# A change to a kernel

A Trainium2 kernel in raw Bass. Each change is traced through the code before it is run; then its result is given, and at the end why.

## The inputs

From the reference program:

~~~python
kernel_name = 'mk_gnn_resnorm_d1_gnn_r32_19520d'
_drawn_inputs = setup_inputs
def setup_inputs(seed: int=0):
    np.random.seed(seed)
    _w = jnp.asarray
    def _rec_inputs():
        import jax
        import jax.numpy as jnp
        _gk = jax.random.key(seed)
        x = -0.0008691 + 1 * jax.random.normal(jax.random.fold_in(_gk, 1), (3125, 64), jnp.float32)
        _s = jax.random.randint(jax.random.fold_in(_gk, 2), (25000,), 0, 3125, jnp.int32)
        _d = jax.random.randint(jax.random.fold_in(_gk, 3), (25000,), 0, 3125, jnp.int32)
        _loop = jnp.arange(3125, dtype=jnp.int32)
        src = jnp.concatenate([_s, _d, _loop])
        dst = jnp.concatenate([_d, _s, _loop])
        _o = jnp.argsort(dst, stable=True)
        src = src[_o]
        dst = dst[_o]
        edge_attr_8 = -0.000153872 + 1.00011 * jax.random.normal(jax.random.fold_in(_gk, 12), (53125, 8), jnp.float32)
        return (x, src, dst, edge_attr_8)
    x, src, dst, edge_attr_8 = _rec_inputs()
    def _L0_gnn_setup():
        import jax, jax.numpy as jnp
        import numpy as np
        N_NODES = 625
        N_EDGES = 31250
        C = 64
        H = 64
        N_BASIS = 8
        key = jax.random.key(seed)
        ks = jax.random.split(key, 10)
        def glorot(k, shape):
            fan_in, fan_out = (shape[0], shape[1])
            lim = np.sqrt(6.0 / (fan_in + fan_out)).astype(np.float32)
            return jax.random.uniform(k, shape, jnp.float32, -lim, lim)
        return {'p': jax.random.normal(ks[0], (N_NODES, C), jnp.float32), 'idx_i': jax.random.randint(ks[1], (N_EDGES,), 0, N_NODES), 'idx_j': jax.random.randint(ks[2], (N_EDGES,), 0, N_NODES), 'basis': jax.random.normal(ks[3], (N_EDGES, N_BASIS), jnp.float32), 'pp_W': glorot(ks[4], (C, C)), 'pp_b': jnp.zeros((C,), jnp.float32), 'pi_W1': glorot(ks[5], (2 * C, H)), 'pi_b1': jnp.zeros((H,), jnp.float32), 'pi_W2': glorot(ks[6], (H, H * N_BASIS)), 'ii_W': glorot(ks[7], (H, C)), 'ii_b': jnp.zeros((C,), jnp.float32)}
    _L0_gnn_all = _L0_gnn_setup()
    _L0_gnn_in = {k: v for k, v in _L0_gnn_all.items() if k in ('pp_W', 'pp_b', 'pi_W1', 'pi_b1', 'pi_W2', 'ii_W', 'ii_b')}
    del _L0_gnn_all
    return {'x': x, 'src': src, 'dst': dst, 'edge_attr_8': edge_attr_8, 'L0_gnn_pp_W': _L0_gnn_in['pp_W'], 'L0_gnn_pp_b': _L0_gnn_in['pp_b'], 'L0_gnn_pi_W1': _L0_gnn_in['pi_W1'], 'L0_gnn_pi_b1': _L0_gnn_in['pi_b1'], 'L0_gnn_pi_W2': _L0_gnn_in['pi_W2'], 'L0_gnn_ii_W': _L0_gnn_in['ii_W'], 'L0_gnn_ii_b': _L0_gnn_in['ii_b']}
def setup_inputs(seed=0):
    import zlib
    import numpy as np
    out = dict(_drawn_inputs(seed))
    spreads = {'L0_gnn_pp_b': (0.0, 0.1), 'L0_gnn_pi_b1': (0.0, 0.1), 'L0_gnn_ii_b': (0.0, 0.1)}
    factors = {}
    for name, (base, spread) in spreads.items():
        noise = np.random.default_rng([zlib.crc32(name.encode()), seed]).standard_normal(out[name].shape)
        drawn = base * np.exp(spread * noise) if base else spread * noise
        out[name] = jnp.asarray(drawn.astype(out[name].dtype))
    for name, factor in factors.items():
        out[name] = (out[name] * factor).astype(out[name].dtype)
    return out
~~~

## The kernel

This version passes the check below.

~~~python
import concourse.bass as bass
from concourse import mybir
from contextlib import ExitStack
F32 = mybir.dt.float32
F16 = mybir.dt.float16
BF16 = mybir.dt.bfloat16
I32 = mybir.dt.int32
U32 = mybir.dt.uint32
ALU = mybir.AluOpType
ACT = mybir.ActivationFunctionType
AX = mybir.AxisListType
def gnn_residual_norm_kernel(nc, x, src, dst, basis, pp_w, pp_b, pi_w1, pi_b1, pi_w2, ii_w, ii_b, out):
    P = 128
    N, C = x.shape
    E = src.shape[0]
    NB = basis.shape[1]
    H = ii_w.shape[0]
    EPP = E // P
    TAIL = E - P * EPP
    TG = 4
    TA = 3
    TILES = EPP + 1
    GROUPS = TILES // TG
    assert TILES % (2 * TG) == 0 and TAIL <= P and C == H == 64
    HALF = (N + 1) // 2 + 1
    REST = N - HALF
    SB_COLS = HALF // 4
    assert HALF % 4 == 0 and SB_COLS <= 512
    BLK = -(-HALF // P)
    FULL = HALF // BLK
    HTAIL = (HALF - FULL * BLK, REST - FULL * BLK)
    USED = FULL + 1
    assert all(0 < n < BLK for n in HTAIL) and 96 <= FULL < P
    TABLE_CHUNKS = ((0, 6), (6, BLK))
    assert max(HTAIL) <= 6
    CHUNKS = [(lo, min(lo + 4, BLK)) for lo in range(0, BLK, 4)]
    a_table = nc.dram_tensor("a_table", (N, H), F32, kind="Internal").ap()
    b_table = nc.dram_tensor("b_table", (N, H), F32, kind="Internal").ap()
    ctx = ExitStack()
    with ctx:
        def sb(name, shape, dt=F32):
            return ctx.enter_context(nc.sbuf_tensor(name, shape, dt))
        def sem(name):
            return ctx.enter_context(nc.semaphore(name))
        bank = [ctx.enter_context(nc.psum_tensor(f"bank{i}", [P, 512], F32)) for i in range(8)]
        sums_ps = bank[0:4]
        hv_ps = bank[4:6]
        turn_ps = bank[6:8]
        index = sb("index", [P, 2, TILES], I32)
        basis_sb = sb("basis_sb", [P, TILES, NB])
        x_sb = sb("x_sb", [P, 2, BLK, C])
        w_diag = sb("w_diag", [P, 2, C])
        w1_diag = sb("w1_diag", [P, 2, 2, H])
        b1_row = sb("b1_row", [P, 2, 2, H])
        ppb_col = sb("ppb_col", [P, 1])
        w2_sb = sb("w2_sb", [H, H * NB])
        iib_row = sb("iib_row", [P, C])
        iiw_sb = sb("iiw_sb", [H, C])
        ident = sb("ident", [P, P])
        node_i = sb("node_i", [P, HALF], I32)
        node_row = sb("node_row", [P, HALF], F16)
        x_pairs = sb("x_pairs", [P, BLK, 2, C])
        x_turned = sb("x_turned", [P, BLK * P])
        p1_turned = sb("p1_turned", [P, BLK * P])
        ab_sb = sb("ab_sb", [P, 2, 2, BLK, H])
        ident16 = sb("ident16", [P, P], F16)
        w2_turned = sb("w2_turned", [H, NB, 2, H])
        v_f = sb("v_f", [P, NB * C])
        v_parts = sb("v_parts", [P, 2, NB * C], F16)
        zeros = sb("zeros", [P, 512], BF16)
        src_f = sb("src_f", [P, TILES])
        upper = sb("upper", [P, TILES])
        place = sb("place", [P, TILES, 3], I32)
        stage = sb("stage", [P, 2, 2, TG], I32)
        rows = sb("rows", [P, 2, 2, TG, H])
        basis_g = sb("basis_g", [P, 2, TG, NB])
        place_g = sb("place_g", [P, 2, TG, 3], I32)
        h_sb = sb("h_sb", [P, 2, TG, H])
        h_parts = sb("h_parts", [P, 2, TG, 2, H], F16)
        h_turned = sb("h_turned", [P, 2, TG, P], F16)
        prod = sb("prod", [P, 2, TG, NB + 1, C])
        z_sb = sb("z_sb", [P, 2, TG, C])
        msg = sb("msg", [P, 2, TG, C])
        split = sb("split", [P, 2, TG, 2, C], F16)
        parts = sb("parts", [P, 2, TG, 2, 2, C], F16)
        onehot = sb("onehot", [P, 2, TG, HALF], F16)
        agg = sb("agg", [P, USED * BLK])
        y = sb("y", [P, 2, BLK, C])
        sq = sb("sq", [P, 2, BLK, C])
        x_sum = sb("x_sum", [P, 2, BLK])
        xc = sb("xc", [P, 2, BLK, C])
        centre = sb("centre", [P, P])
        mean_of = sb("mean_of", [P, P])
        var = sb("var", [P, 2, BLK])
        std = sb("std", [P, 2, BLK])
        rstd = sb("rstd", [P, 2, BLK])
        eps = sb("eps", [P, 1])
        root_eps = sb("root_eps", [P, 1])
        s_index = sem("s_index")
        s_basis = sem("s_basis")
        s_iib = sem("s_iib")
        s_x = sem("s_x")
        s_w = sem("s_w")
        s_w1 = sem("s_w1")
        s_w2 = sem("s_w2")
        s_pre = sem("s_pre")
        s_xclear = sem("s_xclear")
        s_wclear = sem("s_wclear")
        s_ident = sem("s_ident")
        s_iota = sem("s_iota")
        s_dve = sem("s_dve")
        s_pairs = sem("s_pairs")
        s_xt = sem("s_xt")
        s_xc = sem("s_xc")
        s_p1 = sem("s_p1")
        s_th = sem("s_th")
        s_ab = sem("s_ab")
        s_abc = sem("s_abc")
        s_w2t = sem("s_w2t")
        s_w2c = sem("s_w2c")
        s_v = sem("s_v")
        s_vc = sem("s_vc")
        s_tables = sem("s_tables")
        staged = sem("staged")
        pool_turns = sem("pool_turns")
        gathered = [sem("gathered0"), sem("gathered1")]
        h_added = sem("h_added")
        h_high = sem("h_high")
        h_ready = sem("h_ready")
        h_transposed = sem("h_transposed")
        h_copied = sem("h_copied")
        hv_ready = sem("hv_ready")
        act_products = sem("act_products")
        dve_products = sem("dve_products")
        z_ready = sem("z_ready")
        activated = sem("activated")
        placed = sem("placed")
        rest_ready = sem("rest_ready")
        parts_ready = sem("parts_ready")
        onehot_ready = sem("onehot_ready")
        scattered = sem("scattered")
        sums_done = sem("sums_done")
        agg_ready = sem("agg_ready")
        agg_turned = sem("agg_turned")
        y_ready = sem("y_ready")
        s_centre = sem("s_centre")
        squared = sem("squared")
        y_var = sem("y_var")
        y_std = sem("y_std")
        y_rstd = sem("y_rstd")
        normed = sem("normed")
        stored = sem("stored")
        block = ctx.enter_context(nc.Block())
        def by_partition(t):
            return [t[h * HALF:h * HALF + FULL * BLK, :].rearrange("(p j) c -> p j c", j=BLK) for h in range(2)]
        def last_nodes(t, h):
            lo = h * HALF + FULL * BLK
            return t[lo:lo + HTAIL[h], :].rearrange("(o j) c -> o j c", o=1)
        def write_table(eng, table, i):
            for lo, hi in TABLE_CHUNKS:
                eng.wait_ge(s_abc, (hi + 1) // 2)
                for h, whole in enumerate(by_partition(table)):
                    eng.dma_start(whole[:, lo:hi, :], ab_sb[0:FULL, i, h, lo:hi, :]).then_inc(s_tables, 16)
                    if lo == 0:
                        eng.dma_start(last_nodes(table, h), ab_sb[FULL:USED, i, h, 0:HTAIL[h], :]).then_inc(s_tables, 16)
        N_TABLES = 16 * 2 * 2 * (len(TABLE_CHUNKS) + 1)
        @block.sync
        def _(sp):
            for h, whole in enumerate(by_partition(x)):
                sp.dma_start(x_sb[0:96, h, :, :], whole[0:96, :, :]).then_inc(s_x, 16)
            sp.wait_ge(s_xclear, 1)
            for h, whole in enumerate(by_partition(x)):
                sp.dma_start(x_sb[96:FULL, h, :, :], whole[96:FULL, :, :]).then_inc(s_x, 16)
                sp.dma_start(x_sb[FULL:USED, h, 0:HTAIL[h], :], last_nodes(x, h)).then_inc(s_x, 16)
            sp.wait_ge(s_pre, 1)
            for i, v in enumerate((src, dst)):
                sp.dma_start(index[:, i, 0:EPP], v[0:P * EPP].rearrange("(p t) -> p t", t=EPP)).then_inc(s_index, 16)
                sp.dma_start(index[0:TAIL, i, EPP:TILES], v[P * EPP:E].rearrange("(p t) -> p t", t=1)).then_inc(s_index, 16)
            write_table(sp, a_table, 0)
            sp.dma_start(basis_sb[:, 0:EPP, :], basis[0:P * EPP, :].rearrange("(p t) b -> p t b", t=EPP)).then_inc(s_basis, 16)
            sp.dma_start(basis_sb[0:TAIL, EPP, :], basis[P * EPP:E, :]).then_inc(s_basis, 16)
            for q, (lo, hi) in enumerate(CHUNKS):
                sp.wait_ge(normed, q + 1)
                for h, whole in enumerate(by_partition(out)):
                    sp.dma_start(whole[:, lo:hi, :], y[0:FULL, h, lo:hi, :]).then_inc(stored, 16)
                    if lo == 0:
                        sp.dma_start(last_nodes(out, h), y[FULL:USED, h, 0:HTAIL[h], :]).then_inc(stored, 16)
            sp.wait_ge(stored, 16 * (2 * len(CHUNKS) + 2))
        @block.gpsimd
        def _(pool):
            pool.memset(w_diag[:, :, :], 0.0)
            pool.memset(w1_diag[:, :, :, :], 0.0)
            pool.memset(b1_row[:, :, :, :], 0.0).then_inc(s_wclear, 1)
            pool.memset(ident[:, :], 0.0).then_inc(s_ident, 1)
            pool.wait_ge(s_ident, 1)
            pool.affine_select(out=ident[:, :], in_=ident[:, :], compare_op=ALU.not_equal, fill=1.0,
                               base=0, pattern=[[-1, P]], channel_multiplier=1).then_inc(s_ident, 1)
            pool.iota(node_i[:, :], pattern=[[1, HALF]], base=0, channel_multiplier=0).then_inc(s_iota, 1)
            def gather(g, slot, first):
                pool.wait_ge(staged, g + 1)
                if not first:
                    pool.wait_ge(h_added, g - 1)
                pool.sem_inc(pool_turns, 1)
                for t in range(TG):
                    for i, table in enumerate((a_table, b_table)):
                        pool.indirect_dma_start(
                            rows[:, slot, i, t, :], None, table[:, :],
                            bass.IndirectOffsetOnAxis(stage[:, slot, i, t:t + 1].bitcast(U32), 0)
                        ).then_inc(gathered[slot], 16)
            pool.wait_ge(s_tables, N_TABLES)
            gather(0, 0, True)
            gather(1, 1, True)
            with pool.Fori(1, GROUPS // 2) as i:
                gather(2 * i, 0, False)
                gather(2 * i + 1, 1, False)
        @block.vector
        def _(dve):
            v = nc.vector
            step = [0]
            def chain(inst):
                step[0] += 1
                inst.then_inc(s_dve, 1)
                dve.wait_ge(s_dve, step[0])
            v.memset(x_sb[96:P, :, :, :], 0.0).then_inc(s_xclear, 1)
            v.memset(index[:, :, EPP:TILES], 0)
            v.memset(basis_sb[:, EPP, :], 0.0).then_inc(s_pre, 1)
            v.memset(place[:, EPP:TILES, :], 0)
            v.memset(zeros[:, :], 0.0)
            v.memset(eps[:, :], 1e-5)
            v.memset(agg[:, HALF:USED * BLK], 0.0)
            dve.wait_ge(s_x, 16 * 6)
            for lo, hi in CHUNKS:
                v.tensor_copy(x_pairs[:, lo:hi, :, :].rearrange("p j h c -> p h j c"), x_sb[:, :, lo:hi, :]).then_inc(s_pairs, 1)
            dve.wait_ge(s_ident, 2)
            v.tensor_copy(ident16[:, :], ident[:, :])
            def stage_index(g, slot):
                v.tensor_copy(stage[:, slot, :, :], index[:, :, bass.ds(TG * g, TG)]).then_inc(staged, 1)
            dve.wait_ge(s_index, 16 * 4)
            stage_index(0, 0)
            stage_index(1, 1)
            for b in range(4):
                dve.wait_ge(s_xt, b + 1)
                n = min(512, BLK * P - 512 * b)
                v.tensor_copy(x_turned[:, 512 * b:512 * b + n], bank[b][:, 0:n]).then_inc(s_xc, 1)
            dve.wait_ge(s_w1, 16 * 3)
            for q in range((BLK + 1) // 2):
                dve.wait_ge(s_ab, q + 1)
                k = min(2, BLK - 2 * q)
                v.tensor_tensor(ab_sb[:, :, :, 2 * q:2 * q + k, :].rearrange("p a h j c -> p (a h) j c"),
                                bank[q][:, 0:k * 256].rearrange("p (j n c) -> p n j c", n=4, c=H),
                                b1_row[:, :, :, :].rearrange("p a h c -> p (a h) c").unsqueeze(2).to_broadcast([P, 4, k, H]),
                                ALU.add).then_inc(s_abc, 1)
            dve.wait_ge(s_w2t, 1)
            v.tensor_copy(w2_turned[:, :, :, :],
                          bank[4][0:H, :].rearrange("j (b k) -> j b k", k=H).unsqueeze(2).to_broadcast([H, NB, 2, H])
                          ).then_inc(s_w2c, 1)
            dve.wait_ge(s_v, 1)
            chain(v.tensor_copy(v_f[:, :], bank[5][:, :]))
            chain(v.tensor_copy(v_parts[:, 0, :], v_f[:, :]))
            v.tensor_tensor(v_parts[:, 1, :], v_f[:, :], v_parts[:, 0, :], ALU.subtract).then_inc(s_vc, 1)
            dve.wait_ge(s_iota, 1)
            v.tensor_copy(node_row[:, :], node_i[:, :])
            chain(v.tensor_copy(src_f[:, :], index[:, 0, :]))
            chain(v.tensor_scalar(upper[:, :], src_f[:, :], float(HALF), None, ALU.is_ge))
            for rows_of, cols in ((slice(0, P), slice(0, EPP)), (slice(0, TAIL), slice(EPP, TILES))):
                v.scalar_tensor_tensor(out=place[rows_of, cols, 0].bitcast(F32), in0=upper[rows_of, cols], scalar=-float(HALF),
                                       in1=src_f[rows_of, cols], op0=ALU.mult, op1=ALU.add)
                v.tensor_scalar(place[rows_of, cols, 1], upper[rows_of, cols], -1.0, None, ALU.add)
                last = v.tensor_scalar(place[rows_of, cols, 2], upper[rows_of, cols], -1.0, None, ALU.mult)
            chain(last)
            chain(v.memset(mean_of[:, :], 0.0))
            for h in range(2):
                last = v.memset(mean_of[64 * h:64 * h + 64, C * h:C * h + C], 1.0 / C)
            chain(last)
            v.tensor_tensor(centre[:, :], ident[:, :], mean_of[:, :], ALU.subtract).then_inc(s_centre, 1)
            chain(v.tensor_reduce(x_sum[:, :, :], x_sb[:, :, :, :], axis=AX.X, op=ALU.add))
            chain(v.scalar_tensor_tensor(out=xc[:, :, :, :].rearrange("p h j c -> p (h j) c"),
                                         in0=x_sum[:, :, :].rearrange("p h j -> p (h j)").unsqueeze(2).to_broadcast([P, 2 * BLK, C]),
                                         scalar=-1.0 / C, in1=x_sb[:, :, :, :].rearrange("p h j c -> p (h j) c"),
                                         op0=ALU.mult, op1=ALU.add))
            chain(v.tensor_scalar(xc[:, :, :, :], xc[:, :, :, :], 2.0, None, ALU.mult))
            dve.wait_ge(s_basis, 16 * 2)
            dve.wait_ge(s_iib, 16)
            chain(v.tensor_copy(prod[:, :, :, NB, :].rearrange("p s t c -> p (s t) c"),
                                iib_row[:, :].unsqueeze(1).to_broadcast([P, 2 * TG, C])))
            def take_h(g, pair, slot, stage_next):
                dve.wait_ge(gathered[slot], 2 * TG * 16 * (pair + 1))
                if stage_next:
                    stage_index(g + 2, slot)
                v.tensor_tensor(h_sb[:, slot, :, :], rows[:, slot, 0, :, :], rows[:, slot, 1, :, :],
                                ALU.add).then_inc(h_added, 1)
                v.tensor_copy(basis_g[:, slot, :, :], basis_sb[:, bass.ds(TG * g, TG), :])
                dve.wait_ge(h_added, g + 1)
                v.tensor_copy(h_parts[:, slot, :, 0, :], h_sb[:, slot, :, :]).then_inc(h_high, 1)
                dve.wait_ge(h_high, g + 1)
                v.tensor_tensor(h_parts[:, slot, :, 1, :], h_sb[:, slot, :, :], h_parts[:, slot, :, 0, :],
                                ALU.subtract).then_inc(h_ready, 1)
            def sum_products(g, slot):
                if TA < TG:
                    dve.wait_ge(hv_ready, TG * (g + 1))
                for t in range(TA, TG):
                    v.tensor_tensor(prod[:, slot, t, 0:NB, :], hv_ps[t % 2][:, :].rearrange("p (b c) -> p b c", c=C),
                                    basis_g[:, slot, t, :].unsqueeze(2).to_broadcast([P, NB, C]),
                                    ALU.mult).then_inc(dve_products, 1)
                dve.wait_ge(act_products, TA * (g + 1))
                if TA < TG:
                    dve.wait_ge(dve_products, g + 1)
                v.tensor_reduce(z_sb[:, slot, :, :], prod[:, slot, :, :, :].rearrange("p t b c -> p t c b"),
                                axis=AX.X, op=ALU.add).then_inc(z_ready, 1)
            def scatter_operands(g, slot, first):
                v.tensor_copy(place_g[:, slot, :, :], place[:, bass.ds(TG * g, TG), :]).then_inc(placed, 1)
                dve.wait_ge(placed, g + 1)
                if not first:
                    dve.wait_ge(scattered, TG * (g - 1))
                for t in range(TG):
                    v.tensor_scalar(onehot[:, slot, t, :], node_row[:, :], place_g[:, slot, t, 0:1].bitcast(F32), None,
                                    ALU.is_equal).then_inc(onehot_ready, 1)
                dve.wait_ge(activated, g + 1)
                v.tensor_tensor(split[:, slot, :, 1, :], msg[:, slot, :, :], split[:, slot, :, 0, :],
                                ALU.subtract).then_inc(rest_ready, 1)
                dve.wait_ge(rest_ready, g + 1)
                for part in range(2):
                    last = v.tensor_tensor(parts[:, slot, :, part, :, :].bitcast(I32),
                                           split[:, slot, :, part, :].bitcast(I32).unsqueeze(2).to_broadcast([P, TG, 2, C // 2]),
                                           place_g[:, slot, :, 1:3].unsqueeze(3).to_broadcast([P, TG, 2, C // 2]),
                                           ALU.bitwise_and)
                last.then_inc(parts_ready, 1)
            take_h(0, 0, 0, True)
            for g in (1, 2, 3):
                take_h(g, g // 2, g % 2, True)
                sum_products(g - 1, 1 - g % 2)
                scatter_operands(g - 1, 1 - g % 2, g < 3)
            with dve.Fori(2, GROUPS // 2 - 1) as i:
                for slot in range(2):
                    take_h(2 * i + slot, i, slot, True)
                    sum_products(2 * i + slot - 1, 1 - slot)
                    scatter_operands(2 * i + slot - 1, 1 - slot, False)
            for g in (GROUPS - 2, GROUPS - 1):
                take_h(g, g // 2, g % 2, False)
                sum_products(g - 1, 1 - g % 2)
                scatter_operands(g - 1, 1 - g % 2, False)
            sum_products(GROUPS - 1, 1)
            scatter_operands(GROUPS - 1, 1, False)
            for b in (0, 2):
                dve.wait_ge(sums_done, b + 1)
                v.tensor_copy(agg[:, b * SB_COLS:(b + 1) * SB_COLS], sums_ps[b][:, 0:SB_COLS]).then_inc(agg_ready, 1)
            for q, (lo, hi) in enumerate(CHUNKS):
                dve.wait_ge(agg_turned, q + 1)
                v.tensor_tensor(y[0:USED, :, lo:hi, :], xc[0:USED, :, lo:hi, :],
                                bank[4 + q][0:USED, 0:(hi - lo) * P].rearrange("p (j h c) -> p h j c", h=2, c=C),
                                ALU.add).then_inc(y_ready, 1)
            for q, (lo, hi) in enumerate(CHUNKS):
                dve.wait_ge(squared, q + 1)
                v.tensor_reduce(var[0:USED, :, lo:hi], sq[0:USED, :, lo:hi, :], axis=AX.X, op=ALU.add).then_inc(y_var, 1)
            for q, (lo, hi) in enumerate(CHUNKS):
                dve.wait_ge(y_std, q + 1)
                v.reciprocal(rstd[0:USED, :, lo:hi], std[0:USED, :, lo:hi]).then_inc(y_rstd, 1)
                dve.wait_ge(y_rstd, q + 1)
                v.tensor_tensor(y[0:USED, :, lo:hi, :], y[0:USED, :, lo:hi, :],
                                rstd[0:USED, :, lo:hi].unsqueeze(3).to_broadcast([USED, 2, hi - lo, C]),
                                ALU.mult).then_inc(normed, 1)
        @block.scalar
        def _(act):
            a = nc.scalar
            act.wait_ge(s_wclear, 1)
            for h in range(2):
                part = slice(64 * h, 64 * h + 64)
                act.dma_start(w_diag[part, h, :], pp_w[:, :]).then_inc(s_w, 16)
                act.dma_start(ppb_col[part, :], pp_b.rearrange("(p o) -> p o", o=1)).then_inc(s_w, 16)
            for h in range(2):
                act.dma_start(w1_diag[64 * h:64 * h + 64, :, h, :], pi_w1.rearrange("(a k) c -> k a c", a=2)).then_inc(s_w1, 16)
            act.dma_start(b1_row[:, 0, :, :], pi_b1.rearrange("(o h c) -> o h c", o=1, h=1).to_broadcast([P, 2, H])).then_inc(s_w1, 16)
            act.wait_ge(s_w, 16 * 4)
            for b in range(4):
                act.wait_ge(s_p1, b + 1)
                n = min(512, BLK * P - 512 * b)
                a.activation(p1_turned[:, 512 * b:512 * b + n], bank[4 + b][:, 0:n], ACT.Tanh,
                             bias=ppb_col[:, 0:1]).then_inc(s_th, 1)
            act.dma_start(iiw_sb[:, :], ii_w[:, :]).then_inc(s_w2, 16)
            act.dma_start(w2_sb[:, :], pi_w2[:, :]).then_inc(s_w2, 16)
            write_table(act, b_table, 1)
            act.dma_start(iib_row[:, :], ii_b.rearrange("(o c) -> o c", o=1).to_broadcast([P, C])).then_inc(s_iib, 16)
            def copy_h(g, slot):
                act.wait_ge(h_transposed, g + 1)
                a.activation(h_turned[:, slot, :, :], turn_ps[slot][:, 0:TG * P // 2].bitcast(F16).rearrange("p (t e) -> p t e", e=P),
                             ACT.Copy).then_inc(h_copied, 1)
            def products(g, slot, t):
                act.wait_ge(hv_ready, TG * g + t + 1)
                for b in range(NB):
                    last = a.activation(prod[:, slot, t, b, :], hv_ps[t % 2][:, b * C:(b + 1) * C], ACT.Copy,
                                        scale=basis_g[:, slot, t, b:b + 1])
                last.then_inc(act_products, 1)
            def messages(g, slot, first):
                act.wait_ge(z_ready, g + 1)
                if not first:
                    act.wait_ge(parts_ready, g - 1)
                a.activation(msg[:, slot, :, :], z_sb[:, slot, :, :], ACT.Tanh)
                a.activation(split[:, slot, :, 0, :], z_sb[:, slot, :, :], ACT.Tanh).then_inc(activated, 1)
            def group(g, slot, first_messages, back=True):
                copy_h(g, slot)
                for t in range(TA):
                    products(g, slot, t)
                    if t == 0 and back:
                        messages(g - 1, 1 - slot, first_messages)
            group(0, 0, True, back=False)
            for g in (1, 2, 3):
                group(g, g % 2, g < 3)
            with act.Fori(2, GROUPS // 2) as i:
                for slot in range(2):
                    group(2 * i + slot, slot, False)
            messages(GROUPS - 1, 1, False)
            a.activation(root_eps[:, :], eps[:, :], ACT.Sqrt)
            for b in (1, 3):
                act.wait_ge(sums_done, b + 1)
                a.activation(agg[:, b * SB_COLS:(b + 1) * SB_COLS], sums_ps[b][:, 0:SB_COLS], ACT.Copy).then_inc(agg_ready, 1)
            for q, (lo, hi) in enumerate(CHUNKS):
                act.wait_ge(y_ready, q + 1)
                a.activation(sq[0:USED, :, lo:hi, :], y[0:USED, :, lo:hi, :], ACT.Square).then_inc(squared, 1)
            for q, (lo, hi) in enumerate(CHUNKS):
                act.wait_ge(y_var, q + 1)
                a.activation(std[0:USED, :, lo:hi], var[0:USED, :, lo:hi], ACT.Sqrt, bias=eps[0:USED, 0:1],
                             scale=1.0 / C).then_inc(y_std, 1)
        @block.tensor
        def _(pe):
            m = nc.tensor
            pe.wait_ge(s_ident, 2)
            for j in range(BLK):
                if j % 4 == 0:
                    pe.wait_ge(s_pairs, j // 4 + 1)
                last = m.transpose(bank[j // 4][:, (j % 4) * P:(j % 4 + 1) * P],
                                   x_pairs[:, j, :, :].rearrange("p h c -> p (h c)"), ident[:, :])
                if j % 4 == 3 or j == BLK - 1:
                    last.then_inc(s_xt, 1)
            pe.wait_ge(s_w, 16 * 4)
            for b in range(4):
                pe.wait_ge(s_xc, b + 1)
                n = min(512, BLK * P - 512 * b)
                m.matmul(bank[4 + b][:, 0:n], w_diag[:, :, :].rearrange("p h c -> p (h c)"),
                         x_turned[:, 512 * b:512 * b + n], start=True, stop=True).then_inc(s_p1, 1)
            pe.wait_ge(s_w1, 16 * 3)
            for j in range(BLK):
                pe.wait_ge(s_th, j // 4 + 1)
                last = m.matmul(bank[j // 2][:, (j % 2) * 256:(j % 2 + 1) * 256], p1_turned[:, j * P:(j + 1) * P],
                                w1_diag[:, :, :, :].rearrange("p a h c -> p (a h c)"), start=True, stop=True)
                if j % 2 == 1 or j == BLK - 1:
                    last.then_inc(s_ab, 1)
            pe.wait_ge(s_w2, 16 * 2)
            pe.wait_ge(s_abc, (BLK + 1) // 2)
            w2_b = w2_sb[:, :].rearrange("k (j b) -> k b j", b=NB)
            for b in range(NB):
                last = m.transpose(bank[4][0:H, b * H:(b + 1) * H], w2_b[:, b, :], ident[0:H, 0:H])
            last.then_inc(s_w2t, 1)
            pe.wait_ge(s_w2c, 1)
            for b in range(NB):
                last = m.matmul(bank[5][:, b * C:(b + 1) * C], w2_turned[:, b, :, :].rearrange("j d k -> j (d k)"),
                                iiw_sb[:, :], start=True, stop=True)
            last.then_inc(s_v, 1)
            for b in range(4):
                m.matmul(sums_ps[b][:, 0:SB_COLS], zeros[:, 0:P], zeros[:, 0:SB_COLS], start=True, stop=False,
                         skip_group_check=True)
            pe.wait_ge(s_vc, 1)
            def transpose_h(g, slot):
                pe.wait_ge(h_ready, g + 1)
                for t in range(TG):
                    last = m.transpose(turn_ps[slot][:, t * P // 2:(t + 1) * P // 2].bitcast(F16),
                                       h_parts[:, slot, t, :, :].rearrange("p a k -> p (a k)"), ident16[:, :])
                last.then_inc(h_transposed, 1)
            def times_v(g, slot, t, first):
                if t == 0:
                    pe.wait_ge(h_copied, g + 1)
                if TA == TG:
                    if not (first and t < 2):
                        pe.wait_ge(act_products, TG * g + t - 1)
                elif t >= 2:
                    pe.wait_ge(act_products, TA * g + t - 1)
                elif not first and t == 0:
                    pe.wait_ge(act_products, TA * g)
                elif not first:
                    pe.wait_ge(dve_products, g)
                for part in range(2):
                    last = m.matmul(hv_ps[t % 2][:, :], h_turned[:, slot, t, :], v_parts[:, part, :],
                                    start=(part == 0), stop=(part == 1))
                last.then_inc(hv_ready, 1)
            def scatter_tile(g, slot, t, close=False):
                if t == 0:
                    pe.wait_ge(parts_ready, g + 1)
                pe.wait_ge(onehot_ready, TG * g + t + 1)
                for part, b in [(p, b) for b in range(4) for p in range(2)] if close else [(p, b) for p in range(2) for b in range(4)]:
                    last = m.matmul(sums_ps[b][:, 0:SB_COLS],
                                    parts[:, slot, t, part, :, :].rearrange("p h c -> p (h c)"),
                                    onehot[:, slot, t, b * SB_COLS:(b + 1) * SB_COLS],
                                    start=False, stop=close and part == 1, skip_group_check=True)
                    if close and part == 1:
                        last.then_inc(sums_done, 1)
                if not close:
                    last.then_inc(scattered, 1)
            def group(g, slot, first=False, back=True):
                transpose_h(g, slot)
                for t in range(TG):
                    if back and t != 1:
                        scatter_tile(g - 2, slot, max(t - 1, 0))
                    times_v(g, slot, t, first)
                if back:
                    scatter_tile(g - 2, slot, TG - 1)
            for g in range(4):
                group(g, g % 2, first=g == 0, back=g >= 2)
            with pe.Fori(2, GROUPS // 2) as i:
                for slot in range(2):
                    group(2 * i + slot, slot)
            for g in range(GROUPS - 2, GROUPS):
                for t in range(TG):
                    scatter_tile(g, g % 2, t, close=(g, t) == (GROUPS - 1, TG - 1))
            pe.wait_ge(agg_ready, 4)
            pe.wait_ge(z_ready, GROUPS)
            pe.wait_ge(s_centre, 1)
            agg_by_block = agg[:, :].rearrange("p (n j) -> p j n", j=BLK)
            for j in range(BLK):
                last = m.matmul(bank[4 + j // 4][0:USED, (j % 4) * P:(j % 4 + 1) * P], agg_by_block[:, j, :],
                                centre[:, :], start=True, stop=True)
                if j % 4 == 3 or j == BLK - 1:
                    last.then_inc(agg_turned, 1)
_INS = ['x', 'src', 'dst', 'edge_attr_8', 'L0_gnn_pp_W', 'L0_gnn_pp_b', 'L0_gnn_pi_W1', 'L0_gnn_pi_b1',
        'L0_gnn_pi_W2', 'L0_gnn_ii_W', 'L0_gnn_ii_b']
def kernel(**inputs):
    import numpy as _np
    import concourse.bacc as _bacc
    from concourse import mybir as _mybir
    from concourse.bass_utils import run_bass_kernel_spmd as _run
    nc = _bacc.Bacc("TRN2", target_bir_lowering=False, num_devices=1)
    arrays, args = {}, []
    for name in _INS:
        a = _np.ascontiguousarray(inputs[name])
        arrays[f"in_{name}_dram"] = a
        args.append(nc.dram_tensor(f"in_{name}_dram", a.shape, _mybir.dt.from_np(a.dtype), kind="ExternalInput").ap())
    shape = inputs['x'].shape
    args.append(nc.dram_tensor("out_0_dram", tuple(shape), _mybir.dt.float32, kind="ExternalOutput").ap())
    gnn_residual_norm_kernel(nc, *args)
    r = _run(nc, [arrays], core_ids=[0])
    return r.results[0]["out_0_dram"]
~~~

## The check

Each version is built for the chip and then run in the instruction-level simulator with its race detector on. The run must end, and the outputs must be finite and agree with the reference within bounds. A version can fail by a data race, a semaphore race, a deadlock, NaN or inf, wrong values, a read of memory that it has not written, or a refusal by the build. The simulator fills memory that was never written with NaN and refuses most reads of bytes that still belong to an earlier tile.

## Change 1, to the kernel above

~~~diff
--- before.py
+++ after.py
@@ -31,8 +31,9 @@
     HTAIL = (HALF - FULL * BLK, REST - FULL * BLK)
     USED = FULL + 1
     assert all(0 < n < BLK for n in HTAIL) and 96 <= FULL < P
-    TABLE_CHUNKS = ((0, 6), (6, BLK))
-    assert max(HTAIL) <= 6
+    TABLE_CHUNKS = ((0, 8), (8, BLK))
+    assert max(HTAIL) <= 8 and REST // BLK == FULL
+    SPRAY = FULL // 16 * 16
     CHUNKS = [(lo, min(lo + 4, BLK)) for lo in range(0, BLK, 4)]
     a_table = nc.dram_tensor("a_table", (N, H), F32, kind="Internal").ap()
     b_table = nc.dram_tensor("b_table", (N, H), F32, kind="Internal").ap()
@@ -51,7 +52,7 @@
         x_sb = sb("x_sb", [P, 2, BLK, C])
         w_diag = sb("w_diag", [P, 2, C])
         w1_diag = sb("w1_diag", [P, 2, 2, H])
-        b1_row = sb("b1_row", [P, 2, 2, H])
+        b1_row = sb("b1_row", [P, 2, H])
         ppb_col = sb("ppb_col", [P, 1])
         w2_sb = sb("w2_sb", [H, H * NB])
         iib_row = sb("iib_row", [P, C])
@@ -104,7 +105,6 @@
         s_w1 = sem("s_w1")
         s_w2 = sem("s_w2")
         s_pre = sem("s_pre")
-        s_xclear = sem("s_xclear")
         s_wclear = sem("s_wclear")
         s_ident = sem("s_ident")
         s_iota = sem("s_iota")
@@ -114,13 +114,15 @@
         s_xc = sem("s_xc")
         s_p1 = sem("s_p1")
         s_th = sem("s_th")
-        s_ab = sem("s_ab")
-        s_abc = sem("s_abc")
+        s_a_ps = sem("s_a_ps")
+        s_b_ps = sem("s_b_ps")
+        s_a = sem("s_a")
+        s_b = sem("s_b")
         s_w2t = sem("s_w2t")
         s_w2c = sem("s_w2c")
         s_v = sem("s_v")
         s_vc = sem("s_vc")
-        s_tables = sem("s_tables")
+        s_tables = [sem("s_a_table"), sem("s_b_table")]
         staged = sem("staged")
         pool_turns = sem("pool_turns")
         gathered = [sem("gathered0"), sem("gathered1")]
@@ -156,27 +158,26 @@
         def last_nodes(t, h):
             lo = h * HALF + FULL * BLK
             return t[lo:lo + HTAIL[h], :].rearrange("(o j) c -> o j c", o=1)
-        def write_table(eng, table, i):
+        first_x = x[0:USED * BLK, :].rearrange("(p j) c -> p j c", j=BLK)
+        second_x = by_partition(x)[1]
+        def write_table(eng, table, i, h, ready):
             for lo, hi in TABLE_CHUNKS:
-                eng.wait_ge(s_abc, (hi + 1) // 2)
-                for h, whole in enumerate(by_partition(table)):
-                    eng.dma_start(whole[:, lo:hi, :], ab_sb[0:FULL, i, h, lo:hi, :]).then_inc(s_tables, 16)
-                    if lo == 0:
-                        eng.dma_start(last_nodes(table, h), ab_sb[FULL:USED, i, h, 0:HTAIL[h], :]).then_inc(s_tables, 16)
-        N_TABLES = 16 * 2 * 2 * (len(TABLE_CHUNKS) + 1)
+                eng.wait_ge(ready, (hi + 3) // 4)
+                eng.dma_start(by_partition(table)[h][:, lo:hi, :], ab_sb[0:FULL, i, h, lo:hi, :]).then_inc(s_tables[i], 16)
+                if lo == 0:
+                    eng.dma_start(last_nodes(table, h), ab_sb[FULL:USED, i, h, 0:HTAIL[h], :]).then_inc(s_tables[i], 16)
+        N_TABLE = 16 * 2 * (len(TABLE_CHUNKS) + 1)
         @block.sync
         def _(sp):
-            for h, whole in enumerate(by_partition(x)):
-                sp.dma_start(x_sb[0:96, h, :, :], whole[0:96, :, :]).then_inc(s_x, 16)
-            sp.wait_ge(s_xclear, 1)
-            for h, whole in enumerate(by_partition(x)):
-                sp.dma_start(x_sb[96:FULL, h, :, :], whole[96:FULL, :, :]).then_inc(s_x, 16)
-                sp.dma_start(x_sb[FULL:USED, h, 0:HTAIL[h], :], last_nodes(x, h)).then_inc(s_x, 16)
+            sp.dma_start(x_sb[0:SPRAY, 0, :, :], first_x[0:SPRAY, :, :]).then_inc(s_x, 16)
+            sp.dma_start(x_sb[0:SPRAY, 1, :, :], second_x[0:SPRAY, :, :]).then_inc(s_x, 16)
+            sp.dma_start(x_sb[SPRAY:USED, 0, :, :], first_x[SPRAY:USED, :, :]).then_inc(s_x, 16)
             sp.wait_ge(s_pre, 1)
             for i, v in enumerate((src, dst)):
                 sp.dma_start(index[:, i, 0:EPP], v[0:P * EPP].rearrange("(p t) -> p t", t=EPP)).then_inc(s_index, 16)
                 sp.dma_start(index[0:TAIL, i, EPP:TILES], v[P * EPP:E].rearrange("(p t) -> p t", t=1)).then_inc(s_index, 16)
-            write_table(sp, a_table, 0)
+            write_table(sp, a_table, 0, 0, s_a)
+            write_table(sp, b_table, 1, 0, s_b)
             sp.dma_start(basis_sb[:, 0:EPP, :], basis[0:P * EPP, :].rearrange("(p t) b -> p t b", t=EPP)).then_inc(s_basis, 16)
             sp.dma_start(basis_sb[0:TAIL, EPP, :], basis[P * EPP:E, :]).then_inc(s_basis, 16)
             for q, (lo, hi) in enumerate(CHUNKS):
@@ -189,30 +190,33 @@
         @block.gpsimd
         def _(pool):
             pool.memset(w_diag[:, :, :], 0.0)
-            pool.memset(w1_diag[:, :, :, :], 0.0)
-            pool.memset(b1_row[:, :, :, :], 0.0).then_inc(s_wclear, 1)
+            pool.memset(w1_diag[:, :, :, :], 0.0).then_inc(s_wclear, 1)
             pool.memset(ident[:, :], 0.0).then_inc(s_ident, 1)
             pool.wait_ge(s_ident, 1)
             pool.affine_select(out=ident[:, :], in_=ident[:, :], compare_op=ALU.not_equal, fill=1.0,
                                base=0, pattern=[[-1, P]], channel_multiplier=1).then_inc(s_ident, 1)
             pool.iota(node_i[:, :], pattern=[[1, HALF]], base=0, channel_multiplier=0).then_inc(s_iota, 1)
-            def gather(g, slot, first):
+            def fetch(slot, i):
+                for t in range(TG):
+                    pool.indirect_dma_start(
+                        rows[:, slot, i, t, :], None, (a_table, b_table)[i][:, :],
+                        bass.IndirectOffsetOnAxis(stage[:, slot, i, t:t + 1].bitcast(U32), 0)
+                    ).then_inc(gathered[slot], 16)
+            def gather(g, slot):
                 pool.wait_ge(staged, g + 1)
-                if not first:
-                    pool.wait_ge(h_added, g - 1)
+                pool.wait_ge(h_added, g - 1)
                 pool.sem_inc(pool_turns, 1)
-                for t in range(TG):
-                    for i, table in enumerate((a_table, b_table)):
-                        pool.indirect_dma_start(
-                            rows[:, slot, i, t, :], None, table[:, :],
-                            bass.IndirectOffsetOnAxis(stage[:, slot, i, t:t + 1].bitcast(U32), 0)
-                        ).then_inc(gathered[slot], 16)
-            pool.wait_ge(s_tables, N_TABLES)
-            gather(0, 0, True)
-            gather(1, 1, True)
+                fetch(slot, 0)
+                fetch(slot, 1)
+            for i in range(2):
+                pool.wait_ge(s_tables[i], N_TABLE)
+                for g in range(2):
+                    if i == 0:
+                        pool.wait_ge(staged, g + 1)
+                    fetch(g, i)
             with pool.Fori(1, GROUPS // 2) as i:
-                gather(2 * i, 0, False)
-                gather(2 * i + 1, 1, False)
+                gather(2 * i, 0)
+                gather(2 * i + 1, 1)
         @block.vector
         def _(dve):
             v = nc.vector
@@ -221,7 +225,6 @@
                 step[0] += 1
                 inst.then_inc(s_dve, 1)
                 dve.wait_ge(s_dve, step[0])
-            v.memset(x_sb[96:P, :, :, :], 0.0).then_inc(s_xclear, 1)
             v.memset(index[:, :, EPP:TILES], 0)
             v.memset(basis_sb[:, EPP, :], 0.0).then_inc(s_pre, 1)
             v.memset(place[:, EPP:TILES, :], 0)
@@ -243,13 +246,11 @@
                 n = min(512, BLK * P - 512 * b)
                 v.tensor_copy(x_turned[:, 512 * b:512 * b + n], bank[b][:, 0:n]).then_inc(s_xc, 1)
             dve.wait_ge(s_w1, 16 * 3)
-            for q in range((BLK + 1) // 2):
-                dve.wait_ge(s_ab, q + 1)
-                k = min(2, BLK - 2 * q)
-                v.tensor_tensor(ab_sb[:, :, :, 2 * q:2 * q + k, :].rearrange("p a h j c -> p (a h) j c"),
-                                bank[q][:, 0:k * 256].rearrange("p (j n c) -> p n j c", n=4, c=H),
-                                b1_row[:, :, :, :].rearrange("p a h c -> p (a h) c").unsqueeze(2).to_broadcast([P, 4, k, H]),
-                                ALU.add).then_inc(s_abc, 1)
+            for q, (lo, hi) in enumerate(CHUNKS):
+                dve.wait_ge(s_a_ps, q + 1)
+                v.tensor_tensor(ab_sb[:, 0, :, lo:hi, :],
+                                bank[q][:, 0:(hi - lo) * P].rearrange("p (j h c) -> p h j c", h=2, c=H),
+                                b1_row[:, :, :].unsqueeze(2).to_broadcast([P, 2, hi - lo, H]), ALU.add).then_inc(s_a, 1)
             dve.wait_ge(s_w2t, 1)
             v.tensor_copy(w2_turned[:, :, :, :],
                           bank[4][0:H, :].rearrange("j (b k) -> j b k", k=H).unsqueeze(2).to_broadcast([H, NB, 2, H])
@@ -307,7 +308,7 @@
                     dve.wait_ge(dve_products, g + 1)
                 v.tensor_reduce(z_sb[:, slot, :, :], prod[:, slot, :, :, :].rearrange("p t b c -> p t c b"),
                                 axis=AX.X, op=ALU.add).then_inc(z_ready, 1)
-            def scatter_operands(g, slot, first):
+            def one_hots(g, slot, first):
                 v.tensor_copy(place_g[:, slot, :, :], place[:, bass.ds(TG * g, TG), :]).then_inc(placed, 1)
                 dve.wait_ge(placed, g + 1)
                 if not first:
@@ -315,6 +316,7 @@
                 for t in range(TG):
                     v.tensor_scalar(onehot[:, slot, t, :], node_row[:, :], place_g[:, slot, t, 0:1].bitcast(F32), None,
                                     ALU.is_equal).then_inc(onehot_ready, 1)
+            def message_parts(g, slot):
                 dve.wait_ge(activated, g + 1)
                 v.tensor_tensor(split[:, slot, :, 1, :], msg[:, slot, :, :], split[:, slot, :, 0, :],
                                 ALU.subtract).then_inc(rest_ready, 1)
@@ -325,6 +327,9 @@
                                            place_g[:, slot, :, 1:3].unsqueeze(3).to_broadcast([P, TG, 2, C // 2]),
                                            ALU.bitwise_and)
                 last.then_inc(parts_ready, 1)
+            def scatter_operands(g, slot, first):
+                one_hots(g, slot, first)
+                message_parts(g, slot)
             take_h(0, 0, 0, True)
             for g in (1, 2, 3):
                 take_h(g, g // 2, g % 2, True)
@@ -335,12 +340,16 @@
                     take_h(2 * i + slot, i, slot, True)
                     sum_products(2 * i + slot - 1, 1 - slot)
                     scatter_operands(2 * i + slot - 1, 1 - slot, False)
-            for g in (GROUPS - 2, GROUPS - 1):
-                take_h(g, g // 2, g % 2, False)
-                sum_products(g - 1, 1 - g % 2)
-                scatter_operands(g - 1, 1 - g % 2, False)
+            take_h(GROUPS - 2, GROUPS // 2 - 1, 0, False)
+            sum_products(GROUPS - 3, 1)
+            scatter_operands(GROUPS - 3, 1, False)
+            one_hots(GROUPS - 2, 0, False)
+            take_h(GROUPS - 1, GROUPS // 2 - 1, 1, False)
+            sum_products(GROUPS - 2, 0)
+            message_parts(GROUPS - 2, 0)
+            one_hots(GROUPS - 1, 1, False)
             sum_products(GROUPS - 1, 1)
-            scatter_operands(GROUPS - 1, 1, False)
+            message_parts(GROUPS - 1, 1)
             for b in (0, 2):
                 dve.wait_ge(sums_done, b + 1)
                 v.tensor_copy(agg[:, b * SB_COLS:(b + 1) * SB_COLS], sums_ps[b][:, 0:SB_COLS]).then_inc(agg_ready, 1)
@@ -362,6 +371,9 @@
         @block.scalar
         def _(act):
             a = nc.scalar
+            act.dma_start(x_sb[SPRAY:FULL, 1, :, :], second_x[SPRAY:FULL, :, :]).then_inc(s_x, 16)
+            act.dma_start(x_sb[FULL:USED, 1, 0:HTAIL[1], :], last_nodes(x, 1)).then_inc(s_x, 16)
+            act.dma_start(x_sb[FULL:USED, 1, HTAIL[1]:BLK, :], x[0:BLK - HTAIL[1], :].rearrange("(o j) c -> o j c", o=1)).then_inc(s_x, 16)
             act.wait_ge(s_wclear, 1)
             for h in range(2):
                 part = slice(64 * h, 64 * h + 64)
@@ -369,7 +381,7 @@
                 act.dma_start(ppb_col[part, :], pp_b.rearrange("(p o) -> p o", o=1)).then_inc(s_w, 16)
             for h in range(2):
                 act.dma_start(w1_diag[64 * h:64 * h + 64, :, h, :], pi_w1.rearrange("(a k) c -> k a c", a=2)).then_inc(s_w1, 16)
-            act.dma_start(b1_row[:, 0, :, :], pi_b1.rearrange("(o h c) -> o h c", o=1, h=1).to_broadcast([P, 2, H])).then_inc(s_w1, 16)
+            act.dma_start(b1_row[:, :, :], pi_b1.rearrange("(o h c) -> o h c", o=1, h=1).to_broadcast([P, 2, H])).then_inc(s_w1, 16)
             act.wait_ge(s_w, 16 * 4)
             for b in range(4):
                 act.wait_ge(s_p1, b + 1)
@@ -378,7 +390,12 @@
                              bias=ppb_col[:, 0:1]).then_inc(s_th, 1)
             act.dma_start(iiw_sb[:, :], ii_w[:, :]).then_inc(s_w2, 16)
             act.dma_start(w2_sb[:, :], pi_w2[:, :]).then_inc(s_w2, 16)
-            write_table(act, b_table, 1)
+            write_table(act, a_table, 0, 1, s_a)
+            for q, (lo, hi) in enumerate(CHUNKS):
+                act.wait_ge(s_b_ps, q + 1)
+                a.activation(ab_sb[:, 1, :, lo:hi, :], bank[4 + q][:, 0:(hi - lo) * P].rearrange("p (j h c) -> p h j c", h=2, c=H),
+                             ACT.Copy).then_inc(s_b, 1)
+            write_table(act, b_table, 1, 1, s_b)
             act.dma_start(iib_row[:, :], ii_b.rearrange("(o c) -> o c", o=1).to_broadcast([P, C])).then_inc(s_iib, 16)
             def copy_h(g, slot):
                 act.wait_ge(h_transposed, g + 1)
@@ -438,14 +455,16 @@
                 m.matmul(bank[4 + b][:, 0:n], w_diag[:, :, :].rearrange("p h c -> p (h c)"),
                          x_turned[:, 512 * b:512 * b + n], start=True, stop=True).then_inc(s_p1, 1)
             pe.wait_ge(s_w1, 16 * 3)
-            for j in range(BLK):
-                pe.wait_ge(s_th, j // 4 + 1)
-                last = m.matmul(bank[j // 2][:, (j % 2) * 256:(j % 2 + 1) * 256], p1_turned[:, j * P:(j + 1) * P],
-                                w1_diag[:, :, :, :].rearrange("p a h c -> p (a h c)"), start=True, stop=True)
-                if j % 2 == 1 or j == BLK - 1:
-                    last.then_inc(s_ab, 1)
+            for i, ready in enumerate((s_a_ps, s_b_ps)):
+                for j in range(BLK):
+                    pe.wait_ge(s_th, j // 4 + 1 if i == 0 else len(CHUNKS))
+                    last = m.matmul(bank[4 * i + j // 4][:, (j % 4) * P:(j % 4 + 1) * P], p1_turned[:, j * P:(j + 1) * P],
+                                    w1_diag[:, i, :, :].rearrange("p h c -> p (h c)"), start=True, stop=True)
+                    if j % 4 == 3 or j == BLK - 1:
+                        last.then_inc(ready, 1)
             pe.wait_ge(s_w2, 16 * 2)
-            pe.wait_ge(s_abc, (BLK + 1) // 2)
+            pe.wait_ge(s_a, len(CHUNKS))
+            pe.wait_ge(s_b, len(CHUNKS))
             w2_b = w2_sb[:, :].rearrange("k (j b) -> k b j", b=NB)
             for b in range(NB):
                 last = m.transpose(bank[4][0:H, b * H:(b + 1) * H], w2_b[:, b, :], ident[0:H, 0:H])
~~~

### Trace

1. The hunks in order.
- Constants: `TABLE_CHUNKS` becomes (0,8),(8,BLK), with a new assert and `SPRAY`.
- `b1_row` shrinks to [P,2,H]. `s_xclear` goes. `s_ab`/`s_abc` become `s_a_ps`, `s_b_ps`, `s_a`, `s_b`, and `s_tables` becomes a pair.
- `first_x` and `second_x` are new, and `write_table` handles one half per call.
- SP issues three x loads and writes half 0 of both tables.
- Pool no longer clears `b1_row`; the first gathers are split by table.
- DVE loses `v.memset(x_sb[96:P, :, :, :], 0.0)`, adds the bias for table a only, and has its last groups reordered.
- ACT issues three x loads, copies table b from banks 4-7, and writes half 1.
- PE computes a into banks 0-3, then b into banks 4-7.

2. Constants: N=3125, HALF=1564, REST=1561, BLK=13, FULL=120, HTAIL=(4,1), USED=121, SPRAY=112, EPP=415, TAIL=5, TILES=416, GROUPS=104. CHUNKS has four entries, the last being (12,13). REST//BLK=120 equals FULL, so the asserts hold.

3. Are the x loads in bounds and counted? `first_x` is x[0:1573] as 121 by 13. Its loads cover half 0, partitions 0-111 and 112-120. `second_x` is x[1564:3124], loaded for partitions 0-111 by SP and 112-119 by ACT. Partition 120 of half 1 gets node 3124 at j=0 and x[0:12] at j=1..12. The regions are disjoint. Three SP plus three ACT completions give 96, which is `dve.wait_ge(s_x, 16 * 6)`. Closed.

4. Who writes `x_sb` partitions 121-127? The loads end at `USED`=121. The removed memset started at partition 96 and was the only writer of 121-127. The first DVE reader is unchanged: `v.tensor_copy(x_pairs[:, lo:hi, :, :]..., x_sb[:, :, lo:hi, :])`, with all 128 partitions. It therefore reads seven unwritten partitions, 2*13*64 floats each, on every schedule. The simulator holds NaN there, so the copy puts NaN in `x_pairs[121:128]`.

5. Does that NaN stay in unused lanes? The next reader is `m.transpose(bank[j // 4][...], x_pairs[:, j, :, :]..., ident[:, :])`. The Trainium skill on TensorE transpose mode gives it as `out = in.T @ identity`. Taken as a product, each output sums over 128 partitions, including NaN times 0 from 121-127, so every column of the transposed block becomes NaN. `x_turned`, `p1_turned`, `ab_sb` and both tables would follow, and then the output. If the transpose only moves values, NaN stays in columns 121-127 of each block, then in partitions 121-127 of `ab_sb`. Those are not stored, since `write_table` stops at `USED`. In that case the output escapes, but NaN still passes through the copy, the transpose, Tanh and the bias add. `x_sum` and `xc` read all partitions too, while `y` uses only 0:USED. NaN on the way is certain; NaN in the output depends on the transpose model.

6. Why partition 120 matters separately: the block-diagonal product contracts both halves, so NaN in half 1 would reach half 0 nodes 1561-1563. The x[0:12] filler closes that lane. It does nothing for 121-127.

7. Bias: is `b1_row` fully written? Its DMA broadcasts to [P,2,H], all of it, counted in `s_w1` 48. The add for q=3 has a [P,2,1,64] output and bank[3] columns 0:128 as input; the shapes agree. Table b carries no bias, and a+b adds it once. In the old code `b1_row[:, 1]` was zero, so the value is unchanged.

8. PSUM banks: product a into bank 0-3 follows all four `s_xc` waits, so the DVE reads are over. Product b into bank 4-7 waits `s_th` >= 4, so ACT's Tanh reads are over. DVE reads bank q after `s_a_ps` q+1, when PE is on a later bank or on 4-7. ACT reads bank 4+q after `s_b_ps` q+1. The w2 transposes in bank 4 and the zero matmuls in banks 0-3 follow `s_a` 4 and `s_b` 4. Closed.

9. Table writes: for hi=8 the wait is (8+3)//4=2, for hi=13 it is 4. These match chunks ending at 8 and 13. Each table receives 2 halves * 3 DMAs * 16 = 96 = `N_TABLE`. ACT waits `s_a` 4 before its b copies; DVE needs only `s_a_ps` from PE, and PE needs only the finished Tanh work. No cycle.

10. Pool: the first fetches wait table a, then `staged` 1 and 2; table b waits its own 96. Each slot reaches 4*2*16=128, which `take_h` needs for pair 0. The loop starts at g=2 with `h_added` >= 1, and later trips keep that rule. `pool_turns` has no waiter in the kernel. The loop's last g is 103, with `h_added` >= 102. Closed.

11. Can the DVE tail deadlock? `one_hots(102)` waits `scattered` >= 404, groups 0-100. PE group 102 scatters group 100 and needs h_ready 103, act_products 306 to 308, dve_products 102 and parts_ready 101. `take_h(102)`, `sum_products(101)` and `message_parts(101)` precede the wait, and ACT's messages(101) needs z_ready 102, already given. `one_hots(103)` waits 408; PE group 103 needs h_ready 104, dve_products 103 and parts_ready 102. All precede it: `take_h(103)`, `sum_products(102)`, `message_parts(101)`. ACT's messages(102) needs z_ready 103, given. No cycle.

12. Is `parts` slot 0 free for `message_parts(102)`? Group 100 has been scattered by the wait inside `one_hots(102)`. `place_g` slot 0 was last read by `message_parts(100)`, and group 101's waits on `placed` and `rest_ready` lie between on the same engine. Closed.

13. Ranking: the orders, counts and banks close. The one fault is the lost clear of `x_sb[121:128]`, met at the first `x_pairs` copy on every schedule. The root is an unwritten read. Since never-written bytes are filled with NaN, the expected report is NaN, at that copy or after the transpose. A pass remains possible only if a transpose keeps lanes apart and intermediate NaN in unused lanes is tolerated. The forecast is NaN, with an unwritten-read report the nearest alternative.

Verdict before the run: it produces NaN or inf (chance of passing: 23 in 100).

### Result

The version read memory that it had not written, or went out of bounds.

~~~text
RuntimeError: Attempt to read data for sbuf tensor x_sb (id: 8) accessed memory that's partially uninitialized
~~~

## Trying a fix

Step 4 found this fault: the message's partially uninitialized `x_sb` is its partitions 121-127, read by the `x_pairs` copy. Clear the padding in `x_pairs` instead, keeping loads unguarded, and stop the copy, `x_sum` and `xc` at `USED`; the last two make the same read.

~~~diff
--- before.py
+++ after.py
@@ -232,7 +232,8 @@
             v.memset(eps[:, :], 1e-5)
             v.memset(agg[:, HALF:USED * BLK], 0.0)
+            chain(v.memset(x_pairs[96:P, :, :, :], 0.0))
             dve.wait_ge(s_x, 16 * 6)
             for lo, hi in CHUNKS:
-                v.tensor_copy(x_pairs[:, lo:hi, :, :].rearrange("p j h c -> p h j c"), x_sb[:, :, lo:hi, :]).then_inc(s_pairs, 1)
+                v.tensor_copy(x_pairs[0:USED, lo:hi, :, :].rearrange("p j h c -> p h j c"), x_sb[0:USED, :, lo:hi, :]).then_inc(s_pairs, 1)
             dve.wait_ge(s_ident, 2)
             v.tensor_copy(ident16[:, :], ident[:, :])
@@ -275,10 +276,10 @@
             chain(last)
             v.tensor_tensor(centre[:, :], ident[:, :], mean_of[:, :], ALU.subtract).then_inc(s_centre, 1)
-            chain(v.tensor_reduce(x_sum[:, :, :], x_sb[:, :, :, :], axis=AX.X, op=ALU.add))
-            chain(v.scalar_tensor_tensor(out=xc[:, :, :, :].rearrange("p h j c -> p (h j) c"),
-                                         in0=x_sum[:, :, :].rearrange("p h j -> p (h j)").unsqueeze(2).to_broadcast([P, 2 * BLK, C]),
-                                         scalar=-1.0 / C, in1=x_sb[:, :, :, :].rearrange("p h j c -> p (h j) c"),
+            chain(v.tensor_reduce(x_sum[0:USED, :, :], x_sb[0:USED, :, :, :], axis=AX.X, op=ALU.add))
+            chain(v.scalar_tensor_tensor(out=xc[0:USED, :, :, :].rearrange("p h j c -> p (h j) c"),
+                                         in0=x_sum[0:USED, :, :].rearrange("p h j -> p (h j)").unsqueeze(2).to_broadcast([USED, 2 * BLK, C]),
+                                         scalar=-1.0 / C, in1=x_sb[0:USED, :, :, :].rearrange("p h j c -> p (h j) c"),
                                          op0=ALU.mult, op1=ALU.add))
-            chain(v.tensor_scalar(xc[:, :, :, :], xc[:, :, :, :], 2.0, None, ALU.mult))
+            chain(v.tensor_scalar(xc[0:USED, :, :, :], xc[0:USED, :, :, :], 2.0, None, ALU.mult))
             dve.wait_ge(s_basis, 16 * 2)
             dve.wait_ge(s_iib, 16)
~~~

Every `x_sb` reader now stops at the 121 loaded partitions, and the transposes find zeros in `x_pairs` partitions 121-127. The chained clear finishes before the copies overwrite partitions 96-120, so the overlap is ordered. `y` reads only `xc[0:USED]`. No tile grows and no DMA count changes. The remaining risk is a fault later in the change that the first read hid, in the split tables or the reordered tail; the traced counts there close, so a pass is likely. Chance of passing: 88 in 100.

The patched version passed the check.

The run confirms that the patched version passes; it was not run on a chip. The patch cures the fault: no unloaded row of `x_sb` is read, and zeros feed the transposes. It gives up the saving of one DVE clear, now on `x_pairs` with its own `s_dve` wait, while the x loads stay free of `s_xclear`. The limits on `x_sum` and `xc` were not tested alone.

## Why change 1 failed

The deciding rule is the check's own: a VectorE read that touches bytes never written is refused at the read, whether or not its values reach the output. Before the change, `v.memset(x_sb[96:P, :, :, :], 0.0)` wrote the rows past `USED`, and `s_xclear` held the loads of partitions 96-120 until it had finished.

On a chip (the failing version was not run there) the seven rows hold leftover bytes. Outputs use only `0:USED`, and finite leftovers times the identity's zeros add nothing. Whether leftover NaN or inf bits would spread through the transpose is not settled: the Trainium skill on TensorE gives `out = in.T @ identity` for a transpose-mode MATMUL, which does not decide how such values pass.

The trace in hindsight. The trace found the cause, but its forecast outcome, NaN, was wrong: the run stopped at the read itself. Step 4 decided the cause by finding no writer for 121-127. Its "so the copy puts NaN in `x_pairs[121:128]`" is false: a read of those rows is refused. Step 5's "NaN on the way is certain" and "NaN still passes through the copy" are false for the same reason. Step 13's "the expected report is NaN" is false: the report is the uninitialized read, which it ranked only as "the nearest alternative". Its "A pass remains possible only if a transpose keeps lanes apart and intermediate NaN in unused lanes is tolerated" is false too: the refused read rules out a pass whatever the transpose does. Step 5 left the transpose model open, and the results do not settle it: the failing run stopped before any transpose of unwritten rows, and the patched version transposes zeros there. The counts in steps 2, 3 and 9 to 11 hold, and the patched version, which keeps them, passed.

To carry over. When a clearing memset is dropped because loads now fill the tile, compare the bytes that the loads write, in partitions and in columns, with the bytes that every remaining reader takes. Unwritten bytes that a VectorE instruction reads are reported at the read, before any NaN can travel.
